# A change to a kernel

A Trainium2 kernel in Tile for eight cores. Each change is traced through the code before it is run; then its result is given, and at the end why.

## The inputs

From the reference program:

~~~python
kernel_name = 'mk_audio_tower_d1_tok_audfeat2048_r4_b63ad5'
~~~

The reference program's inputs, by name, type and shape, before any split over the cores:

~~~text
x: bfloat16 [128, 375, 64]
L0_tok_W: bfloat16 [1024, 512]
L0_tok_b: bfloat16 [512]
L0_tok_g1: bfloat16 [1024]
L0_tok_b1: bfloat16 [1024]
L0_tok_g2: bfloat16 [512]
L0_tok_b2: bfloat16 [512]
L0_attn_Wq: bfloat16 [512, 16, 128]
L0_attn_Wk: bfloat16 [512, 4, 128]
L0_attn_Wv: bfloat16 [512, 4, 128]
L0_attn_Wo: bfloat16 [2048, 512]
L0_ffn_gate_w: bfloat16 [512, 8]
L0_ffn_w1: bfloat16 [8, 512, 448]
L0_ffn_w2: bfloat16 [8, 448, 512]
L0_ffn_w3: bfloat16 [8, 512, 448]
L0_ffn_sw1: bfloat16 [512, 448]
L0_ffn_sw2: bfloat16 [448, 512]
L0_ffn_sw3: bfloat16 [512, 448]
L0_ffn_expert_bias: bfloat16 [8]
~~~

## The kernel

This version passes the check below.

~~~python
from concourse import mybir
import concourse.bass as bass
from concourse.masks import make_identity
from concourse.replica_groups import get_cc_xor_peer_info
F32 = mybir.dt.float32
F32R = mybir.dt.float32r
BF = mybir.dt.bfloat16
ACT = mybir.ActivationFunctionType
ALU = mybir.AluOpType
AX = mybir.AxisListType
NB = 16
NP = 23
NT = NB * NP
TS = [(0, 128), (128, 128), (256, 112)]
H, G, D = 16, 4, 128
E, HID = 8, 448
KB = 1024
EW = 3584 + 2048
def input_shard_spec():
    return {"x": (("core_a", "core_b", "hbm"), None, None)}
def kernel(tc, ins, outs):
    nc = tc.nc
    out = outs[0]
    x = ins["x"]
    with tc.sbuf_pool(name="wexp", bufs=1) as o1, tc.sbuf_pool(name="ovB", bufs=1) as ob, \
         tc.sbuf_pool(name="ovC", bufs=1) as oc, \
         tc.sbuf_pool(name="wts", bufs=1) as wp, tc.sbuf_pool(name="act", bufs=1) as ap, \
         tc.sbuf_pool(name="tmp", bufs=2) as tp:
        nc.scalar.preload_act_table_set("natural_log_exp_and_others")
        xt = [o1.tile([128, 1024], BF, name=f"xt{i}", offset=2 * KB * i) for i in range(3)]
        wtok = o1.tile([128, 8, 512], BF, name="wtok", offset=6 * KB)
        wr = o1.tile([128, 8, 512], F32R, name="wr", offset=14 * KB)
        xT = o1.tile([128, 8, NT], F32R, name="xT", offset=30 * KB)
        qs = [nc.sync, nc.scalar]
        n = 0
        for b in range(NB):
            t0 = b * NP
            while t0 < (b + 1) * NP:
                i = t0 // 128
                t1 = min((b + 1) * NP, (i + 1) * 128)
                p0 = t0 - b * NP
                src = x[b, p0 * 16:(p0 + t1 - t0) * 16, :].rearrange("(p i) f -> p (i f)", i=16)
                qs[n % 2].dma_start(out=xt[i][t0 - i * 128:t1 - i * 128, :], in_=src)
                n += 1
                t0 = t1
            if b == 5:
                vecs = wp.tile([16, 128], BF, name="vecs")
                nc.sync.dma_start(out=vecs[0:8, :], in_=ins["L0_tok_g1"].rearrange("(k p) -> k p", p=128))
                nc.scalar.dma_start(out=vecs[8:16, :], in_=ins["L0_tok_b1"].rearrange("(k p) -> k p", p=128))
        wsrc = ins["L0_tok_W"].rearrange("(k p) h -> p k h", p=128)
        for j in range(4):
            qs[j % 2].dma_start(out=wtok[:, 2 * j:2 * j + 2, :], in_=wsrc[:, 2 * j:2 * j + 2, :])
        bc = o1.tile([128, 3, 512], BF, name="bc", offset=42 * KB)
        for j, nm in enumerate(["L0_tok_b", "L0_tok_g2", "L0_tok_b2"]):
            nc.gpsimd.dma_start(out=bc[:, j, :], in_=ins[nm][:].partition_broadcast(128))
        ebias = wp.tile([128, 8], BF, name="ebias")
        nc.gpsimd.dma_start(out=ebias[:], in_=ins["L0_ffn_expert_bias"][:].partition_broadcast(128))
        wk = ob.tile([128, 4, 512], BF, name="wk", offset=0)
        nc.sync.dma_start(out=wk[:], in_=ins["L0_attn_Wk"].rearrange("(k p) h d -> p k (h d)", p=128))
        wv = ob.tile([128, 4, 512], BF, name="wv", offset=4 * KB)
        nc.sync.dma_start(out=wv[:], in_=ins["L0_attn_Wv"].rearrange("(k p) h d -> p k (h d)", p=128))
        wq = [oc.tile([128, 4, 512], BF, name=f"wq{g}", offset=4 * g * KB) for g in range(G)]
        qsrc = ins["L0_attn_Wq"].rearrange("(k p) h d -> p k (h d)", p=128)
        for g in range(G):
            nc.sync.dma_start(out=wq[g][:], in_=qsrc[:, :, g * 512:(g + 1) * 512])
        wo = [ob.tile([128, 4, 512], BF, name=f"wo{g}", offset=(8 + 4 * g) * KB) for g in range(G)]
        osrc = ins["L0_attn_Wo"].rearrange("(h p) c -> p h c", p=128)
        for g in range(G):
            nc.sync.dma_start(out=wo[g][:], in_=osrc[:, 4 * g:4 * g + 4, :])
        wg = wp.tile([128, 4, 8], BF, name="wg")
        nc.sync.dma_start(out=wg[:], in_=ins["L0_ffn_gate_w"].rearrange("(k p) e -> p k e", p=128))
        def load_ffn(t, s1, s3, s2):
            a = t[:, 0:3584].rearrange("p (k c) -> p k c", k=4)
            c = t[:, 3584:EW].rearrange("p (k c) -> p k c", k=4)
            s1 = s1.rearrange("(k p) h -> p k h", p=128)
            s3 = s3.rearrange("(k p) h -> p k h", p=128)
            nc.sync.dma_start(out=a[:, :, 0:384], in_=s1[:, :, 0:384])
            nc.sync.dma_start(out=a[:, :, 512:896], in_=s3[:, :, 0:384])
            nc.sync.dma_start(out=a[:, :, 384:448], in_=s3[:, :, 384:448])
            nc.sync.dma_start(out=a[:, :, 448:512], in_=s1[:, :, 384:448])
            nc.sync.dma_start(out=c[:, 0:3, :], in_=s2[0:384, :].rearrange("(k p) c -> p k c", p=128))
            nc.sync.dma_start(out=c[0:64, 3, :], in_=s2[384:448, :])
        wsh = wp.tile([128, EW], BF, name="wsh")
        load_ffn(wsh[:], ins["L0_ffn_sw1"], ins["L0_ffn_sw3"], ins["L0_ffn_sw2"])
        ident = wp.tile([128, 128], BF, name="ident")
        make_identity(nc, ident[:])
        identF = wp.tile([128, 128], F32, name="identF")
        nc.gpsimd.tensor_copy(identF[:], ident[:])
        ones = wp.tile([128, 128], BF, name="ones")
        nc.vector.memset(ones[:], 1.0)
        eps6 = wp.tile([128, 1], F32, name="eps6")
        nc.vector.memset(eps6[:], 1e-6)
        eps5 = wp.tile([128, 1], F32, name="eps5")
        nc.vector.memset(eps5[:], 1e-5)
        lnsc = wp.tile([128, 1], F32, name="lnsc")
        nc.vector.memset(lnsc[:], -0.5 * 4.852030263919617)
        iota8 = wp.tile([128, 3, 8], F32, name="iota8")
        nc.gpsimd.iota(iota8[:], pattern=[[0, 3], [1, 8]], base=0, channel_multiplier=0,
                       allow_small_or_imprecise_dtypes=True)
        wgr = wp.tile([128, 4, 8], F32R, name="wgr")
        def rstd_of(var, eps, P, nm):
            r = tp.tile([128, 1], F32, name="rs_" + nm, tag="rstd", bufs=6)
            nc.scalar.activation(r[:P], var, ACT.Ln, bias=eps[:P])
            nc.scalar.activation(r[:P], r[:P], ACT.Exp, scale=-0.5)
            return r
        def stats(src_chunks, P):
            nch = len(src_chunks)
            st = tp.tile([128, nch, 6], F32, name="st", tag=f"st{nch}", bufs=3)
            for j, s in enumerate(src_chunks):
                nc.vector.bn_stats(st[:P, j, :], s)
            mv = tp.tile([128, 2], F32, name="mv", tag="mv", bufs=6)
            nc.vector.bn_aggr(mv[:P], st[:P])
            return mv
        def neg_mean_rstd(mv, r, P):
            nb = tp.tile([128, 1], F32, name="nb", tag="nb", bufs=4)
            nc.vector.tensor_scalar(nb[:P], mv[:P, 0:1], r[:P], -1.0, ALU.mult, ALU.mult)
            return nb
        h1 = [ap.tile([128, 512], F32, name=f"h1_{i}") for i in range(3)]
        OC = 16 * KB
        xqT = oc.tile([128, 4, NT], BF, name="xqT", offset=OC)
        xqP = oc.tile([128, 4, NB, 32], BF, name="xqP", offset=OC + 3 * KB)
        kT = oc.tile([128, G, NT], BF, name="kT", offset=OC + 7 * KB)
        vt = oc.tile([128, 4, 512], BF, name="vt", offset=OC + 10 * KB)
        prob = [oc.tile([92, NB, 32], BF, name=f"prob{g}", offset=OC + (14 + g) * KB) for g in range(G)]
        oT = oc.tile([128, H, NT], BF, name="oT", offset=OC + 18 * KB)
        for g in range(G):
            nc.gpsimd.memset(prob[g][:], 0.0)
        nc.gpsimd.memset(xqP[:], 0.0)
        gb = wp.tile([128, 16], F32, name="gb")
        b1b = o1.tile([128, 8, 128], BF, name="b1b", offset=45 * KB)
        cb = o1.tile([128, 512], F32, name="cb", offset=47 * KB)
        cs = o1.tile([128, 512], F32, name="cs", offset=49 * KB)
        onesr = wp.tile([128, 128], F32R, name="onesr")
        nc.vector.tensor_copy(onesr[:], ones[:])
        with tc.psum_pool(name="ps1", bufs=2) as pp:
            pv_ = pp.tile([128, 16], BF, name="pvec", tag="tr")
            nc.tensor.transpose(pv_[:], vecs[:], ident[0:16, 0:16])
            nc.vector.tensor_copy(gb[:], pv_[:])
            nc.gpsimd.tensor_copy(b1b[:], gb[:, 8:16].unsqueeze(2).to_broadcast([128, 8, 128]))
            for i, (t0, P) in enumerate(TS):
                for q in range(2):
                    ptr = pp.tile([128, 4, 128], BF, name="ptr", tag="tr")
                    for k in range(4):
                        nc.tensor.transpose(ptr[:, k, :P], xt[i][:P, (4 * q + k) * 128:(4 * q + k + 1) * 128], ident[:P, :P])
                    if q:
                        nc.scalar.copy(xT[:, 4:8, t0:t0 + P], ptr[:, :, :P])
                    else:
                        nc.vector.tensor_copy(xT[:, 0:4, t0:t0 + P], ptr[:, :, :P])
            for k in range(8):
                if k % 2:
                    nc.scalar.activation(wr[:, k, :], wtok[:, k, :], ACT.Copy, scale=gb[:, k:k + 1])
                else:
                    nc.vector.tensor_scalar_mul(wr[:, k, :], wtok[:, k, :], gb[:, k:k + 1])
            mva, ra, na = [], [], []
            for i, (t0, P) in enumerate(TS):
                mv = stats([xt[i][:P, 0:512], xt[i][:P, 512:1024]], P)
                ra.append(rstd_of(mv[:P, 1:2], eps6, P, "a"))
                nm = tp.tile([128, 1], F32, name="nma", tag="nma", bufs=3)
                nc.vector.tensor_scalar_mul(nm[:P], mv[:P, 0:1], -1.0)
                na.append(nm)
            pw = []
            pb1 = pp.tile([128, 512], F32, name="pb1", tag="cst", bufs=2)
            for k in range(8):
                nc.tensor.matmul(pb1[:], b1b[:, k, :], wtok[:, k, :], start=(k == 0), stop=(k == 7))
            nc.vector.tensor_add(cb[:], pb1[:], bc[:, 0, :])
            for i, (t0, P) in enumerate(TS):
                ps = pp.tile([128, 512], F32, name="ps", tag="mm", bufs=3)
                for k in range(8):
                    nc.tensor.matmul(ps[:P], xT[:, k, t0:t0 + P], wr[:, k, :], start=(k == 0), stop=(k == 7))
                pw.append(ps)
                if i == 0:
                    pcs = pp.tile([128, 512], F32, name="pcs", tag="cst", bufs=2)
                    for k in range(8):
                        nc.tensor.matmul(pcs[:], onesr[:], wr[:, k, :], start=(k == 0), stop=(k == 7))
                    nc.scalar.copy(cs[:], pcs[:])
            hs, rs, ms = [], [], []
            for i, (t0, P) in enumerate(TS):
                hh = o1.tile([128, 512], F32, name=f"hh{i}", offset=(51 + 2 * i) * KB)
                nc.vector.scalar_tensor_tensor(hh[:P], cs[:P], na[i][:P], pw[i][:P], ALU.mult, ALU.add)
                nc.vector.scalar_tensor_tensor(hh[:P], hh[:P], ra[i][:P], cb[:P], ALU.mult, ALU.add)
                mv = stats([hh[:P]], P)
                rs.append(rstd_of(mv[:P, 1:2], eps6, P, "b"))
                ms.append(mv)
                hs.append(hh)
            xqs = []
            for i, (t0, P) in enumerate(TS):
                hh = hs[i]
                nc.vector.scalar_tensor_tensor(hh[:P], hh[:P], ms[i][:P, 0:1], bc[:P, 1, :], ALU.subtract, ALU.mult)
                nc.vector.scalar_tensor_tensor(h1[i][:P], hh[:P], rs[i][:P], bc[:P, 2, :], ALU.mult, ALU.add)
                mv = stats([h1[i][:P]], P)
                r = rstd_of(mv[:P, 1:2], eps5, P, "c")
                nb = neg_mean_rstd(mv, r, P)
                xq = o1.tile([128, 512], BF, name=f"xq{i}", offset=(57 + i) * KB)
                nc.scalar.activation(xq[:P], h1[i][:P], ACT.Identity, bias=nb[:P], scale=r[:P])
                xqs.append(xq)
                pt2 = pp.tile([128, 4, 128], BF, name="pt2", tag="tr")
                for k in range(4):
                    nc.tensor.transpose(pt2[:, k, :P], xq[:P, k * 128:(k + 1) * 128], ident[:P, :P])
                nc.scalar.copy(xqT[:, :, t0:t0 + P], pt2[:, :, :P])
        wx = o1.tile([128, E, EW], BF, name="wx", offset=0)
        for e in (6, 7, 0, 1, 2, 3, 4, 5):
            load_ffn(wx[:, e, :], ins["L0_ffn_w1"][e], ins["L0_ffn_w3"][e], ins["L0_ffn_w2"][e])
        with tc.psum_pool(name="ps2", bufs=1) as pp:
            def mm_bank():
                return pp.tile([128, 512], F32, name="mmb", tag="mm", bufs=5)
            nc.gpsimd.tensor_copy(xqP[:, :, :, 0:NP], xqT[:].rearrange("p k (b t) -> p k b t", t=NP))
            ks = []
            for g in range(G):
                pk = mm_bank()
                for k in range(4):
                    nc.tensor.matmul(pk[:, :NT], wk[:, k, g * 128:(g + 1) * 128], xqT[:, k, :NT],
                                     start=(k == 0), stop=(k == 3))
                kr = tp.tile([128, NT], BF, name="kr", tag="kr", bufs=2)
                nc.vector.tensor_copy(kr[:], pk[:, :NT])
                ksq = tp.tile([128, NT], BF, name="ksq", tag="ksq", bufs=2)
                nc.scalar.activation(ksq[:], pk[:, :NT], ACT.Square)
                ks.append((kr, ksq))
                pks = mm_bank()
                nc.tensor.matmul(pks[:, :NT], ones[:], ksq[:], start=True, stop=True)
                rk = tp.tile([128, NT], F32, name="rk", tag="rk", bufs=2)
                nc.scalar.activation(rk[:], pks[:, :NT], ACT.Ln, bias=eps6[:], scale=1.0 / 128)
                nc.scalar.activation(rk[:], rk[:], ACT.Exp, scale=-0.5)
                nc.vector.tensor_mul(kT[:, g, :], kr[:], rk[:])
            def emit_v(bb):
                pvv = mm_bank()
                for k in range(4):
                    nc.tensor.matmul(pvv[:], xqP[:, k, 4 * bb:4 * bb + 4, :], wv[:, k, :], start=(k == 0), stop=(k == 3))
                nc.scalar.copy(vt[:, bb, :], pvv[:])
            st_ = {}
            def emit_q(g):
                qT = tp.tile([128, NB, 4, NP], BF, name="qT", tag="qT")
                qsq = tp.tile([128, NB, 4, NP], BF, name="qsq", tag="qsq")
                for hh_ in range(4):
                    pq = mm_bank()
                    for k in range(4):
                        nc.tensor.matmul(pq[:, :NT], wq[g][:, k, hh_ * 128:(hh_ + 1) * 128], xqT[:, k, :NT],
                                         start=(k == 0), stop=(k == 3))
                    pqv = pq[:, :NT].rearrange("p (b t) -> p b t", t=NP)
                    if hh_ == 0:
                        nc.vector.tensor_copy(qT[:, :, hh_, :], pqv)
                    else:
                        nc.scalar.copy(qT[:, :, hh_, :], pqv)
                nc.vector.tensor_mul(qsq[:], qT[:], qT[:])
                st_["q", g] = (qT, qsq)
            def emit_s(g):
                qT, qsq = st_["q", g]
                pS = pp.tile([92, 512], F32, name="pS", tag="S", bufs=2)
                S = pS[:, 0:NT].rearrange("p (b t) -> p b t", t=NP)
                pr = pS[:, NT:NT + NB]
                for b in range(NB):
                    nc.tensor.matmul(S[:, b, :], qT[:, b], kT[:, g, b * NP:(b + 1) * NP],
                                     start=True, stop=True)
                for b in range(NB):
                    nc.tensor.matmul(pr[:, b:b + 1], qsq[:, b], ones[:, 0:1], start=True, stop=True)
                rq = tp.tile([92, NB], F32, name="rq", tag="rq")
                nc.scalar.activation(rq[:], pr, ACT.Ln, bias=eps6[:92], scale=1.0 / 128)
                nc.scalar.activation(rq[:], rq[:], ACT.Exp, bias=lnsc[:92], scale=-0.5)
                mx = tp.tile([92, NB], F32, name="mx", tag="mx")
                nc.vector.reduce_max(mx[:], S, axis=AX.X)
                sc = tp.tile([92, NB, NP], F32, name="sc", tag="sc")
                nc.vector.tensor_sub(sc[:], S, mx[:].unsqueeze(2).to_broadcast([92, NB, NP]))
                nc.vector.tensor_mul(sc[:], sc[:], rq[:].unsqueeze(2).to_broadcast([92, NB, NP]))
                nc.scalar.activation(sc[:], sc[:], ACT.Exp)
                st_["s", g] = sc
            def emit_p(g):
                sc = st_["s", g]
                sm = tp.tile([92, NB], F32, name="sm", tag="sm")
                nc.vector.reduce_sum(sm[:], sc[:], axis=AX.X)
                nc.vector.reciprocal(sm[:], sm[:])
                nc.vector.tensor_mul(prob[g][:, :, 0:NP], sc[:], sm[:].unsqueeze(2).to_broadcast([92, NB, NP]))
            def emit_t(g):
                pT = pp.tile([128, 4, 92], BF, name="pT", tag="pT")
                for bb in range(4):
                    nc.tensor.transpose(pT[:, bb, :], prob[g][:, 4 * bb:4 * bb + 4, :], ident[:92, :92])
                PT = tp.tile([128, 4, 92], BF, name="PT", tag="PT")
                nc.vector.tensor_copy(PT[:], pT[:])
                st_["t", g] = PT
            def emit_pv(g):
                PT = st_["t", g]
                for j in range(4):
                    po = mm_bank()
                    for bb in range(4):
                        nc.tensor.matmul(po[:, bb * 92:(bb + 1) * 92],
                                         vt[32 * j:32 * j + NP, bb, g * 128:(g + 1) * 128],
                                         PT[32 * j:32 * j + NP, bb, :], start=True, stop=True)
                    dst = oT[:, 4 * g:4 * g + 4, :].rearrange("p h (bb j t) -> p j bb h t", j=4, t=NP)[:, j]
                    src = po[:, :NT].rearrange("p (bb h t) -> p bb h t", h=4, t=NP)
                    if j % 2:
                        nc.scalar.copy(dst, src)
                    else:
                        nc.vector.tensor_copy(dst, src)
            emit_q(0)
            emit_v(0)
            emit_v(1)
            emit_s(0)
            emit_q(1)
            emit_v(2)
            emit_v(3)
            emit_s(1)
            emit_p(0)
            emit_q(2)
            emit_t(0)
            emit_s(2)
            emit_p(1)
            emit_pv(0)
            emit_q(3)
            emit_t(1)
            emit_s(3)
            emit_p(2)
            emit_pv(1)
            emit_t(2)
            emit_p(3)
            emit_pv(2)
            emit_t(3)
            emit_pv(3)
        h2 = h1
        xfT = oc.tile([128, 4, NT], BF, name="xfT", offset=0)
        xfR = oc.tile([128, 4, NT], F32R, name="xfR", offset=3 * KB)
        scT = oc.tile([8, NT], BF, name="scT", offset=9 * KB)
        nc.vector.tensor_copy(wgr[:], wg[:])
        sel = oc.tile([8, 8, 128], BF, name="sel", offset=10 * KB)
        nc.vector.tensor_copy(sel[:], ident[0:8, 0:8].unsqueeze(2).to_broadcast([8, 8, 128]))
        lg = ap.tile([128, 3, 8], F32, name="lg")
        nc.vector.memset(lg[:], 0.0)
        wsc = ap.tile([128, 3, 8], BF, name="wsc")
        with tc.psum_pool(name="ps3", bufs=2) as pp:
            pso = []
            def emit_wo(i):
                t0, P = TS[i]
                ps = pp.tile([128, 512], F32, name="pso", tag="mm")
                for h in range(H):
                    nc.tensor.matmul(ps[:P], oT[:, h, t0:t0 + P], wo[h // 4][:, h % 4, :], start=(h == 0), stop=(h == H - 1))
                nc.vector.tensor_add(h2[i][:P], ps[:P], h1[i][:P])
                mv = stats([h2[i][:P]], P)
                r = rstd_of(mv[:P, 1:2], eps5, P, "d")
                xf = tp.tile([128, 512], F32, name="xf", tag="hh", bufs=2)
                nc.vector.tensor_scalar(xf[:P], h2[i][:P], mv[:P, 0:1], r[:P], ALU.subtract, ALU.mult)
                return xf
            def emit_tr(i, xf):
                t0, P = TS[i]
                pt2 = pp.tile([128, 4, 128], F32, name="pt3", tag="tr")
                for k in range(4):
                    nc.tensor.transpose(pt2[:, k, :P], xf[:P, k * 128:(k + 1) * 128], identF[:P, :P])
                nc.vector.tensor_copy(xfT[:, :, t0:t0 + P], pt2[:, :, :P])
                nc.scalar.copy(xfR[:, :, t0:t0 + P], pt2[:, :, :P])
            def emit_gate(i):
                t0, P = TS[i]
                pl = pp.tile([128, 8], F32, name="pl", tag="pl")
                for k in range(4):
                    nc.tensor.matmul(pl[:P], xfR[:, k, t0:t0 + P], wgr[:, k, :], start=(k == 0), stop=(k == 3))
                nc.vector.tensor_copy(lg[:P, i, :], pl[:P])
            x0 = emit_wo(0)
            x1 = emit_wo(1)
            emit_tr(0, x0)
            x2 = emit_wo(2)
            emit_tr(1, x1)
            emit_gate(0)
            emit_gate(1)
            emit_tr(2, x2)
            emit_gate(2)
            def sm_tile(nm, w=8):
                return tp.tile([128, 3, w], F32, name=nm, tag=nm, bufs=1)
            def b8(t):
                return t[:].to_broadcast([128, 3, 8])
            nm = sm_tile("nm", 1)
            nc.vector.tensor_reduce(nm[:], lg[:], axis=AX.X, op=ALU.max)
            se = sm_tile("se")
            nc.vector.tensor_sub(se[:], lg[:], b8(nm))
            nc.scalar.activation(se[:], se[:], ACT.Exp)
            ssum = sm_tile("ssum", 1)
            nc.vector.reduce_sum(ssum[:], se[:], axis=AX.X)
            nc.vector.reciprocal(ssum[:], ssum[:])
            nc.vector.tensor_mul(se[:], se[:], b8(ssum))
            sb_ = sm_tile("sb_")
            nc.vector.tensor_add(sb_[:], se[:], ebias[:].unsqueeze(1).to_broadcast([128, 3, 8]))
            picks = []
            for rnd in range(2):
                m = sm_tile(f"m{rnd}", 1)
                nc.vector.tensor_reduce(m[:], sb_[:], axis=AX.X, op=ALU.max)
                eq = sm_tile(f"eq{rnd}")
                nc.vector.tensor_tensor(eq[:], sb_[:], b8(m), ALU.is_lt)
                nc.vector.scalar_tensor_tensor(eq[:], eq[:], 16.0, iota8[:], ALU.mult, ALU.add)
                ix = sm_tile(f"ix{rnd}", 1)
                nc.vector.tensor_reduce(ix[:], eq[:], axis=AX.X, op=ALU.min)
                oh = sm_tile(f"oh{rnd}")
                nc.vector.tensor_tensor(oh[:], iota8[:], b8(ix), ALU.is_equal)
                picks.append(oh)
                if rnd == 0:
                    nc.vector.scalar_tensor_tensor(sb_[:], oh[:], -1e30, sb_[:], ALU.mult, ALU.add)
            msk = sm_tile("msk")
            nc.vector.tensor_add(msk[:], picks[0][:], picks[1][:])
            nc.vector.tensor_mul(wsc[:], se[:], msk[:])
            pst = pp.tile([8, 3, 128], BF, name="pst", tag="pst", bufs=1)
            for i, (t0, P) in enumerate(TS):
                nc.tensor.transpose(pst[:, i, :P], wsc[:P, i, :], ident[:P, :P])
                nc.vector.tensor_copy(scT[:, t0:t0 + P], pst[:, i, :P])
        mine = oc.tile([128, 3, 512], BF, name="mine", offset=12 * KB)
        nc.gpsimd.memset(mine[96:128, 2, :], 0.0)
        every = ob.tile([128, 8, 3, 512], BF, name="every", offset=0)
        hT = oc.tile([128, 9, 4, NT], BF, name="hT", offset=OC)
        with tc.psum_pool(name="ps4", bufs=1) as pp:
            for e in range(-1, E):
                wt = wsh[:] if e < 0 else wx[:, e, :]
                a = wt[:, 0:3584].rearrange("p (k c) -> p k c", k=4)
                if e < 0:
                    src = xfT
                else:
                    src = tp.tile([128, 4, NT], BF, name="xs", tag="qT")
                    pb = pp.tile([128, 512], F32, name="pb", tag="mm", bufs=6)
                    nc.tensor.matmul(pb[:, :NT], sel[:, e, :], scT[:], start=True, stop=True)
                    nc.vector.tensor_tensor(src[:], xfT[:], pb[:, :NT].unsqueeze(1).to_broadcast([128, 4, NT]), ALU.mult)
                hv = hT[:, e + 1]
                for m in range(4):
                    if m < 3:
                        pa = pp.tile([128, 512], F32, name="pa", tag="mm", bufs=6)
                        pg = pp.tile([128, 512], F32, name="pg", tag="mm", bufs=6)
                        for w, pw in ((0, pa), (1, pg)):
                            for k in range(4):
                                nc.tensor.matmul(pw[:, :NT], a[:, k, w * 512 + m * 128:w * 512 + (m + 1) * 128], src[:, k, :],
                                                 start=(k == 0), stop=(k == 3))
                        sl = tp.tile([128, NT], BF, name="sl", tag="sl", bufs=3)
                        nc.scalar.activation(sl[:], pa[:, :NT], ACT.Silu)
                        nc.vector.tensor_mul(hv[:, m, :], sl[:], pg[:, :NT])
                    else:
                        pa = pp.tile([128, 512], F32, name="pa", tag="mm", bufs=6)
                        for k in range(4):
                            nc.tensor.matmul(pa[:, :NT], a[:, k, 384:512], src[:, k, :],
                                             start=(k == 0), stop=(k == 3))
                        sl = tp.tile([128, NT], BF, name="sl", tag="sl", bufs=3)
                        nc.scalar.activation(sl[0:64, :], pa[64:128, :NT], ACT.Silu)
                        nc.vector.tensor_mul(hv[0:64, m, :], sl[0:64, :], pa[0:64, :NT])
            for i, (t0, P) in enumerate(TS):
                py = pp.tile([128, 512], F32, name="py", tag="py", bufs=2)
                for e in range(-1, E):
                    wt = wsh[:] if e < 0 else wx[:, e, :]
                    c = wt[:, 3584:EW].rearrange("p (k c) -> p k c", k=4)
                    for k in range(4):
                        hi = 64 if k == 3 else 128
                        nc.tensor.matmul(py[:P], hT[0:hi, e + 1, k, t0:t0 + P], c[0:hi, k, :],
                                         start=(e < 0 and k == 0), stop=(e == E - 1 and k == 3))
                nc.vector.tensor_add(mine[:P, i, :], py[:P], h2[i][:P])
        of = out.rearrange("(r b) p c -> r (b p) c", r=8)
        with tc.collective(replica_groups=[list(range(8))], shared_outs=[every[:]], sems=3) as cc:
            for arm in tc.SwitchCoreId([mybir.EngineType.Pool]):
                rank = arm.logical % 8
                if rank != 0:
                    info = get_cc_xor_peer_info(arm.logical, rank, node_id_4=arm.node_id_4)
                    for i, (t0, P) in enumerate(TS):
                        cc.remote_dma(every[:, rank, i, :], mine[:, i, :], remote_sem=cc.sems[i],
                                      pid=info.peer_pid, routing_id=info.peer_routing_id,
                                      dma_engine_mask=info.peer_dma_mask)
                else:
                    cc.wait_entry_barrier(synchronizes=[every[:]])
                    need = sum(bin(get_cc_xor_peer_info(arm.logical + r, r, node_id_4=arm.node_id_4).peer_dma_mask).count("1")
                               for r in range(1, 8))
                    for i, (t0, P) in enumerate(TS):
                        nc.gpsimd.dma_start(out=of[0, t0:t0 + P, :], in_=mine[:P, i, :])
                        cc.wait_inc(cc.sems[i], need, acquire=[every[:, :, i, :]])
                        nc.gpsimd.dma_start(out=of[1:8, t0:t0 + P, :].rearrange("r p c -> p r c"), in_=every[:P, 1:8, i, :])
~~~

## The check

Each version is built for the chip and then run in the instruction-level simulator with its race detector on. The run must end, and the outputs must be finite and agree with the reference within bounds. A version can fail by a data race, a semaphore race, a deadlock, NaN or inf, wrong values, a read of memory that it has not written, or a refusal by the build. The simulator fills memory that was never written with NaN and refuses most reads of bytes that still belong to an earlier tile. Tile gives a tile its slot at its first write; tiles of one tag take their slots in the order in which the code first writes them, while other ready work may be reordered; a deadlock over slots is found when the kernel is built.

## Change 1, to the kernel above

~~~diff
--- before.py
+++ after.py
@@ -31,27 +31,34 @@
         wtok = o1.tile([128, 8, 512], BF, name="wtok", offset=6 * KB)
         wr = o1.tile([128, 8, 512], F32R, name="wr", offset=14 * KB)
         xT = o1.tile([128, 8, NT], F32R, name="xT", offset=30 * KB)
-        qs = [nc.sync, nc.scalar]
-        n = 0
+        def load_x(q, i, row, b0, nb, p0, np_):
+            src = x[b0:b0 + nb, p0 * 16:(p0 + np_) * 16, :].rearrange("b (p i) f -> b p (i f)", i=16)
+            dst = xt[i][row:row + nb * np_, :]
+            if nb == 1:
+                q.dma_start(out=dst, in_=src[0])
+            else:
+                q.dma_start(out=dst.rearrange("(b p) f -> b p f", p=np_), in_=src)
+        vecs = wp.tile([16, 128], BF, name="vecs")
+        brow = wp.tile([1, 512], BF, name="brow")
+        pieces = []
         for b in range(NB):
             t0 = b * NP
             while t0 < (b + 1) * NP:
                 i = t0 // 128
                 t1 = min((b + 1) * NP, (i + 1) * 128)
-                p0 = t0 - b * NP
-                src = x[b, p0 * 16:(p0 + t1 - t0) * 16, :].rearrange("(p i) f -> p (i f)", i=16)
-                qs[n % 2].dma_start(out=xt[i][t0 - i * 128:t1 - i * 128, :], in_=src)
-                n += 1
+                pieces.append((i, t0 - i * 128, b, 1, t0 - b * NP, t1 - t0))
                 t0 = t1
-            if b == 5:
-                vecs = wp.tile([16, 128], BF, name="vecs")
-                nc.sync.dma_start(out=vecs[0:8, :], in_=ins["L0_tok_g1"].rearrange("(k p) -> k p", p=128))
-                nc.scalar.dma_start(out=vecs[8:16, :], in_=ins["L0_tok_b1"].rearrange("(k p) -> k p", p=128))
+        nc.sync.dma_start(out=vecs[0:8, :], in_=ins["L0_tok_g1"].rearrange("(k p) -> k p", p=128))
+        nc.scalar.dma_start(out=vecs[8:16, :], in_=ins["L0_tok_b1"].rearrange("(k p) -> k p", p=128))
+        for j, pc in enumerate(pieces):
+            load_x((nc.sync, nc.scalar)[j % 2] if j < 10 else nc.gpsimd, *pc)
         wsrc = ins["L0_tok_W"].rearrange("(k p) h -> p k h", p=128)
+        qs = [nc.sync, nc.scalar]
         for j in range(4):
             qs[j % 2].dma_start(out=wtok[:, 2 * j:2 * j + 2, :], in_=wsrc[:, 2 * j:2 * j + 2, :])
-        bc = o1.tile([128, 3, 512], BF, name="bc", offset=42 * KB)
-        for j, nm in enumerate(["L0_tok_b", "L0_tok_g2", "L0_tok_b2"]):
+        nc.scalar.dma_start(out=brow[:], in_=ins["L0_tok_b"].rearrange("(o h) -> o h", o=1))
+        bc = o1.tile([128, 2, 512], BF, name="bc", offset=42 * KB)
+        for j, nm in enumerate(["L0_tok_g2", "L0_tok_b2"]):
             nc.gpsimd.dma_start(out=bc[:, j, :], in_=ins[nm][:].partition_broadcast(128))
         ebias = wp.tile([128, 8], BF, name="ebias")
         nc.gpsimd.dma_start(out=ebias[:], in_=ins["L0_ffn_expert_bias"][:].partition_broadcast(128))
@@ -127,95 +134,102 @@
             nc.gpsimd.memset(prob[g][:], 0.0)
         nc.gpsimd.memset(xqP[:], 0.0)
         gb = wp.tile([128, 16], F32, name="gb")
-        b1b = o1.tile([128, 8, 128], BF, name="b1b", offset=45 * KB)
-        cb = o1.tile([128, 512], F32, name="cb", offset=47 * KB)
-        cs = o1.tile([128, 512], F32, name="cs", offset=49 * KB)
-        onesr = wp.tile([128, 128], F32R, name="onesr")
-        nc.vector.tensor_copy(onesr[:], ones[:])
-        with tc.psum_pool(name="ps1", bufs=2) as pp:
-            pv_ = pp.tile([128, 16], BF, name="pvec", tag="tr")
+        gbr = wp.tile([128, 8, 2], F32R, name="gbr")
+        pick1 = wp.tile([1, 2], BF, name="pick1")
+        nc.vector.memset(pick1[:], 0.0)
+        nc.vector.memset(pick1[:, 1:2], 1.0)
+        cs = o1.tile([2, 512], F32R, name="cs", offset=47 * KB)
+        with tc.psum_pool(name="ps1", bufs=1) as pp:
+            pv_ = pp.tile([128, 16], BF, name="pvec", tag="sm", bufs=2)
             nc.tensor.transpose(pv_[:], vecs[:], ident[0:16, 0:16])
             nc.vector.tensor_copy(gb[:], pv_[:])
-            nc.gpsimd.tensor_copy(b1b[:], gb[:, 8:16].unsqueeze(2).to_broadcast([128, 8, 128]))
+            nc.vector.tensor_copy(gbr[:], pv_[:].rearrange("p (t k) -> p k t", t=2))
+            mx_, ep_ = [], []
             for i, (t0, P) in enumerate(TS):
                 for q in range(2):
-                    ptr = pp.tile([128, 4, 128], BF, name="ptr", tag="tr")
+                    ptr = pp.tile([128, 4, 128], BF, name="ptr", tag="tr", bufs=3)
                     for k in range(4):
                         nc.tensor.transpose(ptr[:, k, :P], xt[i][:P, (4 * q + k) * 128:(4 * q + k + 1) * 128], ident[:P, :P])
-                    if q:
-                        nc.scalar.copy(xT[:, 4:8, t0:t0 + P], ptr[:, :, :P])
-                    else:
-                        nc.vector.tensor_copy(xT[:, 0:4, t0:t0 + P], ptr[:, :, :P])
+                    for k in range(4):
+                        kk = 4 * q + k
+                        if k % 2:
+                            nc.scalar.activation(xT[:, kk, t0:t0 + P], ptr[:, k, :P], ACT.Copy, scale=gb[:, kk:kk + 1])
+                        else:
+                            nc.vector.tensor_scalar_mul(xT[:, kk, t0:t0 + P], ptr[:, k, :P], gb[:, kk:kk + 1])
+                mv = stats([xt[i][:P, 0:512], xt[i][:P, 512:1024]], P)
+                ms = tp.tile([128, 2], F32, name="ms", tag="ms", bufs=3)
+                nc.vector.tensor_scalar_mul(ms[:P, 0:1], mv[:P, 0:1], -1.0)
+                nc.scalar.activation(ms[:P, 1:2], mv[:P, 1:2], ACT.Ln, bias=eps6[:P])
+                nc.scalar.activation(ms[:P, 1:2], ms[:P, 1:2], ACT.Exp, scale=0.5)
+                epb = tp.tile([128, 1], F32, name="epb", tag="epb", bufs=3)
+                nc.vector.tensor_scalar(epb[:P], mv[:P, 1:2], 1e-6, 1e-6, ALU.add, ALU.mult)
+                ep_.append(epb)
+                pm = pp.tile([2, 128], F32, name="pm", tag="sm", bufs=2)
+                nc.tensor.transpose(pm[:, :P], ms[:P, :], identF[:P, :P])
+                al = tp.tile([2, 128], F32R, name="al", tag="al", bufs=3)
+                nc.vector.tensor_copy(al[:, :P], pm[:, :P])
+                mx_.append(al)
             for k in range(8):
                 if k % 2:
-                    nc.scalar.activation(wr[:, k, :], wtok[:, k, :], ACT.Copy, scale=gb[:, k:k + 1])
+                    nc.scalar.copy(wr[:, k, :], wtok[:, k, :])
                 else:
-                    nc.vector.tensor_scalar_mul(wr[:, k, :], wtok[:, k, :], gb[:, k:k + 1])
-            mva, ra, na = [], [], []
-            for i, (t0, P) in enumerate(TS):
-                mv = stats([xt[i][:P, 0:512], xt[i][:P, 512:1024]], P)
-                ra.append(rstd_of(mv[:P, 1:2], eps6, P, "a"))
-                nm = tp.tile([128, 1], F32, name="nma", tag="nma", bufs=3)
-                nc.vector.tensor_scalar_mul(nm[:P], mv[:P, 0:1], -1.0)
-                na.append(nm)
+                    nc.vector.tensor_copy(wr[:, k, :], wtok[:, k, :])
+            pcs = pp.tile([2, 512], F32, name="pcs", tag="sm", bufs=2)
             pw = []
-            pb1 = pp.tile([128, 512], F32, name="pb1", tag="cst", bufs=2)
-            for k in range(8):
-                nc.tensor.matmul(pb1[:], b1b[:, k, :], wtok[:, k, :], start=(k == 0), stop=(k == 7))
-            nc.vector.tensor_add(cb[:], pb1[:], bc[:, 0, :])
             for i, (t0, P) in enumerate(TS):
                 ps = pp.tile([128, 512], F32, name="ps", tag="mm", bufs=3)
                 for k in range(8):
-                    nc.tensor.matmul(ps[:P], xT[:, k, t0:t0 + P], wr[:, k, :], start=(k == 0), stop=(k == 7))
+                    if i == 0:
+                        nc.tensor.matmul(pcs[:], gbr[:, k, :], wr[:, k, :], start=(k == 0), stop=False)
+                    nc.tensor.matmul(ps[:P], xT[:, k, t0:t0 + P], wr[:, k, :], start=(k == 0), stop=False)
+                if i == 0:
+                    nc.tensor.matmul(pcs[:], pick1[:], brow[:], start=False, stop=True)
+                    nc.scalar.copy(cs[:], pcs[:])
                 pw.append(ps)
-                if i == 0:
-                    pcs = pp.tile([128, 512], F32, name="pcs", tag="cst", bufs=2)
-                    for k in range(8):
-                        nc.tensor.matmul(pcs[:], onesr[:], wr[:, k, :], start=(k == 0), stop=(k == 7))
-                    nc.scalar.copy(cs[:], pcs[:])
+            for i, (t0, P) in enumerate(TS):
+                nc.tensor.matmul(pw[i][:P], mx_[i][:, :P], cs[:], start=False, stop=True)
             hs, rs, ms = [], [], []
             for i, (t0, P) in enumerate(TS):
+                mv = stats([pw[i][:P]], P)
+                r = tp.tile([128, 1], F32, name="rs_b", tag="rstd", bufs=6)
+                nc.scalar.activation(r[:P], mv[:P, 1:2], ACT.Ln, bias=ep_[i][:P])
+                nc.scalar.activation(r[:P], r[:P], ACT.Exp, scale=-0.5)
                 hh = o1.tile([128, 512], F32, name=f"hh{i}", offset=(51 + 2 * i) * KB)
-                nc.vector.scalar_tensor_tensor(hh[:P], cs[:P], na[i][:P], pw[i][:P], ALU.mult, ALU.add)
-                nc.vector.scalar_tensor_tensor(hh[:P], hh[:P], ra[i][:P], cb[:P], ALU.mult, ALU.add)
-                mv = stats([hh[:P]], P)
-                rs.append(rstd_of(mv[:P, 1:2], eps6, P, "b"))
-                ms.append(mv)
-                hs.append(hh)
-            xqs = []
-            for i, (t0, P) in enumerate(TS):
-                hh = hs[i]
-                nc.vector.scalar_tensor_tensor(hh[:P], hh[:P], ms[i][:P, 0:1], bc[:P, 1, :], ALU.subtract, ALU.mult)
-                nc.vector.scalar_tensor_tensor(h1[i][:P], hh[:P], rs[i][:P], bc[:P, 2, :], ALU.mult, ALU.add)
+                nc.vector.scalar_tensor_tensor(hh[:P], pw[i][:P], mv[:P, 0:1], bc[:P, 0, :], ALU.subtract, ALU.mult)
+                nc.vector.scalar_tensor_tensor(h1[i][:P], hh[:P], r[:P], bc[:P, 1, :], ALU.mult, ALU.add)
                 mv = stats([h1[i][:P]], P)
                 r = rstd_of(mv[:P, 1:2], eps5, P, "c")
                 nb = neg_mean_rstd(mv, r, P)
                 xq = o1.tile([128, 512], BF, name=f"xq{i}", offset=(57 + i) * KB)
                 nc.scalar.activation(xq[:P], h1[i][:P], ACT.Identity, bias=nb[:P], scale=r[:P])
-                xqs.append(xq)
-                pt2 = pp.tile([128, 4, 128], BF, name="pt2", tag="tr")
+                pt2 = pp.tile([128, 4, 128], BF, name="pt2", tag="tr", bufs=3)
                 for k in range(4):
                     nc.tensor.transpose(pt2[:, k, :P], xq[:P, k * 128:(k + 1) * 128], ident[:P, :P])
                 nc.scalar.copy(xqT[:, :, t0:t0 + P], pt2[:, :, :P])
-        wx = o1.tile([128, E, EW], BF, name="wx", offset=0)
-        for e in (6, 7, 0, 1, 2, 3, 4, 5):
-            load_ffn(wx[:, e, :], ins["L0_ffn_w1"][e], ins["L0_ffn_w3"][e], ins["L0_ffn_w2"][e])
+        h2 = h1
+        xfT = oc.tile([128, 4, NT], BF, name="xfT", offset=0)
+        xfR = oc.tile([128, 4, NT], F32R, name="xfR", offset=3 * KB)
         with tc.psum_pool(name="ps2", bufs=1) as pp:
             def mm_bank():
-                return pp.tile([128, 512], F32, name="mmb", tag="mm", bufs=5)
-            nc.gpsimd.tensor_copy(xqP[:, :, :, 0:NP], xqT[:].rearrange("p k (b t) -> p k b t", t=NP))
+                return pp.tile([128, 512], F32, name="mmb", tag="mm", bufs=4)
+            nc.vector.tensor_copy(xqP[:, :, :, 0:NP], xqT[:].rearrange("p k (b t) -> p k b t", t=NP))
             ks = []
             for g in range(G):
                 pk = mm_bank()
                 for k in range(4):
                     nc.tensor.matmul(pk[:, :NT], wk[:, k, g * 128:(g + 1) * 128], xqT[:, k, :NT],
                                      start=(k == 0), stop=(k == 3))
-                kr = tp.tile([128, NT], BF, name="kr", tag="kr", bufs=2)
+                kr = o1.tile([128, NT], BF, name=f"kr{g}", offset=60 * KB + g * 736)
                 nc.vector.tensor_copy(kr[:], pk[:, :NT])
-                ksq = tp.tile([128, NT], BF, name="ksq", tag="ksq", bufs=2)
+                ksq = o1.tile([128, NT], BF, name=f"ksq{g}", offset=63 * KB + g * 736)
                 nc.scalar.activation(ksq[:], pk[:, :NT], ACT.Square)
                 ks.append((kr, ksq))
-                pks = mm_bank()
+            wx = o1.tile([128, E, EW], BF, name="wx", offset=0)
+            for e in (6, 7, 0, 1, 2, 3, 4, 5):
+                load_ffn(wx[:, e, :], ins["L0_ffn_w1"][e], ins["L0_ffn_w3"][e], ins["L0_ffn_w2"][e])
+            def emit_k2(g):
+                kr, ksq = ks[g]
+                pks = pp.tile([128, 512], F32, name="pks", tag="S", bufs=1)
                 nc.tensor.matmul(pks[:, :NT], ones[:], ksq[:], start=True, stop=True)
                 rk = tp.tile([128, NT], F32, name="rk", tag="rk", bufs=2)
                 nc.scalar.activation(rk[:], pks[:, :NT], ACT.Ln, bias=eps6[:], scale=1.0 / 128)
@@ -236,7 +250,7 @@
                         nc.tensor.matmul(pq[:, :NT], wq[g][:, k, hh_ * 128:(hh_ + 1) * 128], xqT[:, k, :NT],
                                          start=(k == 0), stop=(k == 3))
                     pqv = pq[:, :NT].rearrange("p (b t) -> p b t", t=NP)
-                    if hh_ == 0:
+                    if hh_ % 2 == 0:
                         nc.vector.tensor_copy(qT[:, :, hh_, :], pqv)
                     else:
                         nc.scalar.copy(qT[:, :, hh_, :], pqv)
@@ -244,7 +258,7 @@
                 st_["q", g] = (qT, qsq)
             def emit_s(g):
                 qT, qsq = st_["q", g]
-                pS = pp.tile([92, 512], F32, name="pS", tag="S", bufs=2)
+                pS = pp.tile([92, 512], F32, name="pS", tag="S", bufs=1)
                 S = pS[:, 0:NT].rearrange("p (b t) -> p b t", t=NP)
                 pr = pS[:, NT:NT + NB]
                 for b in range(NB):
@@ -269,7 +283,7 @@
                 nc.vector.reciprocal(sm[:], sm[:])
                 nc.vector.tensor_mul(prob[g][:, :, 0:NP], sc[:], sm[:].unsqueeze(2).to_broadcast([92, NB, NP]))
             def emit_t(g):
-                pT = pp.tile([128, 4, 92], BF, name="pT", tag="pT")
+                pT = pp.tile([128, 4, 92], BF, name="pT", tag="mm", bufs=4)
                 for bb in range(4):
                     nc.tensor.transpose(pT[:, bb, :], prob[g][:, 4 * bb:4 * bb + 4, :], ident[:92, :92])
                 PT = tp.tile([128, 4, 92], BF, name="PT", tag="PT")
@@ -289,33 +303,61 @@
                         nc.scalar.copy(dst, src)
                     else:
                         nc.vector.tensor_copy(dst, src)
+            pso = [pp.tile([128, 512], F32, name=f"pso{i}", tag=f"wo{i}", bufs=1) for i in range(3)]
+            def emit_wo(g, i):
+                t0, P = TS[i]
+                for h in range(4 * g, 4 * g + 4):
+                    nc.tensor.matmul(pso[i][:P], oT[:, h, t0:t0 + P], wo[g][:, h % 4, :], start=(h == 0), stop=(h == H - 1))
+            emit_k2(0)
             emit_q(0)
+            emit_k2(1)
             emit_v(0)
             emit_v(1)
+            emit_k2(2)
+            emit_v(2)
+            emit_v(3)
+            emit_k2(3)
             emit_s(0)
             emit_q(1)
-            emit_v(2)
-            emit_v(3)
+            emit_p(0)
             emit_s(1)
-            emit_p(0)
+            emit_t(0)
             emit_q(2)
-            emit_t(0)
+            emit_pv(0)
+            emit_p(1)
             emit_s(2)
-            emit_p(1)
-            emit_pv(0)
+            emit_t(1)
             emit_q(3)
-            emit_t(1)
+            emit_pv(1)
+            emit_p(2)
             emit_s(3)
-            emit_p(2)
-            emit_pv(1)
             emit_t(2)
+            for i in range(3):
+                emit_wo(0, i)
+            emit_pv(2)
             emit_p(3)
-            emit_pv(2)
+            for i in range(3):
+                emit_wo(1, i)
             emit_t(3)
+            for i in range(2):
+                emit_wo(2, i)
             emit_pv(3)
-        h2 = h1
-        xfT = oc.tile([128, 4, NT], BF, name="xfT", offset=0)
-        xfR = oc.tile([128, 4, NT], F32R, name="xfR", offset=3 * KB)
+            emit_wo(2, 2)
+            xfs = []
+            for i, (t0, P) in enumerate(TS):
+                emit_wo(3, i)
+            for i, (t0, P) in enumerate(TS):
+                nc.vector.tensor_add(h2[i][:P], pso[i][:P], h1[i][:P])
+                mv = stats([h2[i][:P]], P)
+                r = rstd_of(mv[:P, 1:2], eps5, P, "d")
+                xf = tp.tile([128, 512], F32, name="xf", tag="hh", bufs=2)
+                nc.vector.tensor_scalar(xf[:P], h2[i][:P], mv[:P, 0:1], r[:P], ALU.subtract, ALU.mult)
+                pt2 = mm_bank()
+                p4 = pt2[:].rearrange("p (k t) -> p k t", k=4)
+                for k in range(4):
+                    nc.tensor.transpose(p4[:, k, :P], xf[:P, k * 128:(k + 1) * 128], identF[:P, :P])
+                nc.vector.tensor_copy(xfT[:, :, t0:t0 + P], p4[:, :, :P])
+                nc.scalar.copy(xfR[:, :, t0:t0 + P], p4[:, :, :P])
         scT = oc.tile([8, NT], BF, name="scT", offset=9 * KB)
         nc.vector.tensor_copy(wgr[:], wg[:])
         sel = oc.tile([8, 8, 128], BF, name="sel", offset=10 * KB)
@@ -323,41 +365,41 @@
         lg = ap.tile([128, 3, 8], F32, name="lg")
         nc.vector.memset(lg[:], 0.0)
         wsc = ap.tile([128, 3, 8], BF, name="wsc")
-        with tc.psum_pool(name="ps3", bufs=2) as pp:
-            pso = []
-            def emit_wo(i):
-                t0, P = TS[i]
-                ps = pp.tile([128, 512], F32, name="pso", tag="mm")
-                for h in range(H):
-                    nc.tensor.matmul(ps[:P], oT[:, h, t0:t0 + P], wo[h // 4][:, h % 4, :], start=(h == 0), stop=(h == H - 1))
-                nc.vector.tensor_add(h2[i][:P], ps[:P], h1[i][:P])
-                mv = stats([h2[i][:P]], P)
-                r = rstd_of(mv[:P, 1:2], eps5, P, "d")
-                xf = tp.tile([128, 512], F32, name="xf", tag="hh", bufs=2)
-                nc.vector.tensor_scalar(xf[:P], h2[i][:P], mv[:P, 0:1], r[:P], ALU.subtract, ALU.mult)
-                return xf
-            def emit_tr(i, xf):
-                t0, P = TS[i]
-                pt2 = pp.tile([128, 4, 128], F32, name="pt3", tag="tr")
+        mine = oc.tile([128, 3, 512], BF, name="mine", offset=12 * KB)
+        nc.gpsimd.memset(mine[96:128, 2, :], 0.0)
+        every = ob.tile([128, 8, 3, 512], BF, name="every", offset=0)
+        hT = oc.tile([128, 9, 4, NT], BF, name="hT", offset=OC)
+        with tc.psum_pool(name="ps4", bufs=1) as pp:
+            def ffn_in(e, src, c0, c1):
+                n = c1 - c0
+                wt = wsh[:] if e < 0 else wx[:, e, :]
+                a = wt[:, 0:3584].rearrange("p (k c) -> p k c", k=4)
+                hv = hT[:, e + 1]
+                for m in range(4):
+                    pa = pp.tile([128, 512], F32, name="pa", tag="mm", bufs=5)
+                    sl = tp.tile([128, NT], BF, name="sl", tag="sl", bufs=3)
+                    if m < 3:
+                        pg = pp.tile([128, 512], F32, name="pg", tag="mm", bufs=5)
+                        for w, pw in ((0, pa), (1, pg)):
+                            for k in range(4):
+                                nc.tensor.matmul(pw[:, :n], a[:, k, w * 512 + m * 128:w * 512 + (m + 1) * 128], src[:, k, c0:c1],
+                                                 start=(k == 0), stop=(k == 3))
+                        nc.scalar.activation(sl[:, :n], pa[:, :n], ACT.Silu)
+                        nc.vector.tensor_mul(hv[:, m, c0:c1], sl[:, :n], pg[:, :n])
+                    else:
+                        for k in range(4):
+                            nc.tensor.matmul(pa[:, :n], a[:, k, 384:512], src[:, k, c0:c1],
+                                             start=(k == 0), stop=(k == 3))
+                        nc.scalar.activation(sl[0:64, :n], pa[64:128, :n], ACT.Silu)
+                        nc.vector.tensor_mul(hv[0:64, m, c0:c1], sl[0:64, :n], pa[0:64, :n])
+            pl = pp.tile([128, 3, 8], F32, name="pl", tag="pl")
+            for i, (t0, P) in enumerate(TS):
                 for k in range(4):
-                    nc.tensor.transpose(pt2[:, k, :P], xf[:P, k * 128:(k + 1) * 128], identF[:P, :P])
-                nc.vector.tensor_copy(xfT[:, :, t0:t0 + P], pt2[:, :, :P])
-                nc.scalar.copy(xfR[:, :, t0:t0 + P], pt2[:, :, :P])
-            def emit_gate(i):
-                t0, P = TS[i]
-                pl = pp.tile([128, 8], F32, name="pl", tag="pl")
-                for k in range(4):
-                    nc.tensor.matmul(pl[:P], xfR[:, k, t0:t0 + P], wgr[:, k, :], start=(k == 0), stop=(k == 3))
-                nc.vector.tensor_copy(lg[:P, i, :], pl[:P])
-            x0 = emit_wo(0)
-            x1 = emit_wo(1)
-            emit_tr(0, x0)
-            x2 = emit_wo(2)
-            emit_tr(1, x1)
-            emit_gate(0)
-            emit_gate(1)
-            emit_tr(2, x2)
-            emit_gate(2)
+                    nc.tensor.matmul(pl[:P, i, :], xfR[:, k, t0:t0 + P], wgr[:, k, :], start=(k == 0), stop=(k == 3))
+                nc.vector.tensor_copy(lg[:P, i, :], pl[:P, i, :])
+                if i == 1:
+                    ffn_in(-1, xfT, 0, 256)
+            ffn_in(-1, xfT, 256, NT)
             def sm_tile(nm, w=8):
                 return tp.tile([128, 3, w], F32, name=nm, tag=nm, bufs=1)
             def b8(t):
@@ -390,45 +432,16 @@
             msk = sm_tile("msk")
             nc.vector.tensor_add(msk[:], picks[0][:], picks[1][:])
             nc.vector.tensor_mul(wsc[:], se[:], msk[:])
-            pst = pp.tile([8, 3, 128], BF, name="pst", tag="pst", bufs=1)
+            pst = pp.tile([8, 3, 128], BF, name="pst", tag="pl")
             for i, (t0, P) in enumerate(TS):
                 nc.tensor.transpose(pst[:, i, :P], wsc[:P, i, :], ident[:P, :P])
                 nc.vector.tensor_copy(scT[:, t0:t0 + P], pst[:, i, :P])
-        mine = oc.tile([128, 3, 512], BF, name="mine", offset=12 * KB)
-        nc.gpsimd.memset(mine[96:128, 2, :], 0.0)
-        every = ob.tile([128, 8, 3, 512], BF, name="every", offset=0)
-        hT = oc.tile([128, 9, 4, NT], BF, name="hT", offset=OC)
-        with tc.psum_pool(name="ps4", bufs=1) as pp:
-            for e in range(-1, E):
-                wt = wsh[:] if e < 0 else wx[:, e, :]
-                a = wt[:, 0:3584].rearrange("p (k c) -> p k c", k=4)
-                if e < 0:
-                    src = xfT
-                else:
-                    src = tp.tile([128, 4, NT], BF, name="xs", tag="qT")
-                    pb = pp.tile([128, 512], F32, name="pb", tag="mm", bufs=6)
-                    nc.tensor.matmul(pb[:, :NT], sel[:, e, :], scT[:], start=True, stop=True)
-                    nc.vector.tensor_tensor(src[:], xfT[:], pb[:, :NT].unsqueeze(1).to_broadcast([128, 4, NT]), ALU.mult)
-                hv = hT[:, e + 1]
-                for m in range(4):
-                    if m < 3:
-                        pa = pp.tile([128, 512], F32, name="pa", tag="mm", bufs=6)
-                        pg = pp.tile([128, 512], F32, name="pg", tag="mm", bufs=6)
-                        for w, pw in ((0, pa), (1, pg)):
-                            for k in range(4):
-                                nc.tensor.matmul(pw[:, :NT], a[:, k, w * 512 + m * 128:w * 512 + (m + 1) * 128], src[:, k, :],
-                                                 start=(k == 0), stop=(k == 3))
-                        sl = tp.tile([128, NT], BF, name="sl", tag="sl", bufs=3)
-                        nc.scalar.activation(sl[:], pa[:, :NT], ACT.Silu)
-                        nc.vector.tensor_mul(hv[:, m, :], sl[:], pg[:, :NT])
-                    else:
-                        pa = pp.tile([128, 512], F32, name="pa", tag="mm", bufs=6)
-                        for k in range(4):
-                            nc.tensor.matmul(pa[:, :NT], a[:, k, 384:512], src[:, k, :],
-                                             start=(k == 0), stop=(k == 3))
-                        sl = tp.tile([128, NT], BF, name="sl", tag="sl", bufs=3)
-                        nc.scalar.activation(sl[0:64, :], pa[64:128, :NT], ACT.Silu)
-                        nc.vector.tensor_mul(hv[0:64, m, :], sl[0:64, :], pa[0:64, :NT])
+            for e in range(E):
+                src = tp.tile([128, 4, NT], BF, name="xs", tag="qT")
+                pb = pp.tile([128, 512], F32, name="pb", tag="mm", bufs=5)
+                nc.tensor.matmul(pb[:, :NT], sel[:, e, :], scT[:], start=True, stop=True)
+                nc.vector.tensor_tensor(src[:], xfT[:], pb[:, :NT].unsqueeze(1).to_broadcast([128, 4, NT]), ALU.mult)
+                ffn_in(e, src, 0, NT)
             for i, (t0, P) in enumerate(TS):
                 py = pp.tile([128, 512], F32, name="py", tag="py", bufs=2)
                 for e in range(-1, E):
~~~

### Trace

1. Hunks in order.
- Inputs: `load_x` and `pieces`; `vecs` and `brow` hoisted; `bc` shrinks to two rows.
- First stage: `gbr`, `pick1` and a two-row `cs` replace `b1b`, `cb` and `onesr`; ps1 has tags `sm`, `tr`, `mm`.
- LN2 reads PSUM `pw` directly, with `ep_` as its epsilon.
- ps2: `mm` 4, `S` 1, `wo0..2`. `kr` and `ksq` move into `o1` at 60 KB and 63 KB. `wx` is written before `emit_k2`. The emit order is new, and Wo accumulates per g.
- ps3 goes away. ps4 holds the gate, routing, the shared expert in two column ranges, and the experts.

2. Loads. For b=5, t0=115 and t1=min(138,128)=128, giving piece (0,115,5,1,0,13); next comes (1,0,5,1,13,10). In `load_x`, `src` is `[1,13,1024]` and `src[0]` fits `xt[0][115:128]`. The `nb == 1` branch is always taken. The last piece ends at row 112 of `xt[2]`, which is the P used there. All rows that are read get written. `vecs` rows 0:8 hold g1 and 8:16 hold b1, both before the transpose.

3. LN1 algebra. The old value was rstd·(x·gW − mean·colsum) + b1W + b. The new PSUM is x·g·W + (−mean)·cs0 + std·cs1. `gbr` is `"p (t k) -> p k t"`, so column 0 is g1 and column 1 is b1. `pick1`=[0,1] adds `brow` to row 1 only. So cs0 = g·W, cs1 = b1·W+b, and PSUM = h/rstd. LN2 of h with eps equals LN2 of PSUM with eps·(var+1e-6), which is `epb`: `1e-6, 1e-6, ALU.add, ALU.mult`. The `Exp` with `scale=0.5` of Ln(var+eps) gives std. Values agree.

4. Operands of that stage. `ms[:P,:]` has both columns written before its transpose. `pm` is F32 from F32 through `identF`. `al` and `cs` are both F32R with K=2, both starting at partition 0. The `pick1`/`brow` matmul is BF with K=1, into the same two-row output as the F32R matmuls before it. The moving size is 512, one bank. VectorE reads one PSUM operand in each `scalar_tensor_tensor`, the other tensor being `bc` in SBUF. `gb[:, kk:kk+1]` is a legal pointer scalar.

5. PSUM groups of that stage. The banks are sm 2 + tr 3 + mm 3 = 8. Is any group's `has_written` state disturbed by interleaving `pcs` with `ps`? They are in different banks; the Trainium skill's PSUM page ties the cleared bits to the bank and quadrants of the output. Each `ps` opens at k=0 and takes its last matmul later with `start=False`, with no other start in that bank. Three `ps` tiles live in three slots. The `sm` tag runs pv_, pm0, pm1, pm2, pcs; each is read by instructions that need no later `sm` tile.

6. Rotating SBUF tiles: `al` and `epb` each have three tiles alive and bufs=3. `ms` the tile has bufs=3; the list named `ms` comes after its last use. `rstd` has 6 slots and short lives.

7. `o1` layout in stage one: xT ends at 30 KB + 11776 B = 41.5 KB; bc 42–44; cs 47–49; hh 51–57; xq 57–60. kr runs 61440 to 64384 and ksq 64512 to 67456. No overlap among them, and 736 is a multiple of 32.

8. `wx` covers 0 to 90112 B, so kr and ksq lie under it. Expert 5 occupies 56320 to 67584, which contains both. In code order `load_ffn(wx...)` precedes `emit_k2`, which reads `kr` and `ksq`. Could the weights land before those reads, or lock up? A tile's release depends on all its accessors, the later ones in `emit_k2` included, and `wx` gets its place at its first write. So the DMAs wait for the K tiles. For a cycle, `emit_k2` would have to need something behind those DMAs. It needs `ones`, `pks`, `rk` and `kT`, with work on TensorE, ScalarE and VectorE; the DMAs sit on sync alone, and no later sync DMA feeds attention. The wait is one-way. How an `offset=` overlap is ordered inside the builder is not printed, so some doubt stays.

9. ps2: mm 4 + S 1 + three wo = 8 banks. The single S slot runs pks0..3, pS0..3. pks is read only by the Ln of `rk`; pS by `rq`, `mx` and `sc`. For `sc` with two slots: sc(2) needs `emit_p(0)`, which is earlier; sc(3) needs `emit_p(1)`, also earlier. qT(2) needs `emit_s(0)`; qT(3) needs `emit_s(1)`; PT(2) needs `emit_pv(0)`; PT(3) needs `emit_pv(1)`. All come earlier in the code, so no slot cycle forms. In `mm`, every tile (pk, pq, pvv, pT, po, pt2) is evacuated by a copy or square that waits on no later `mm` tile.

10. Names before use: all `emit_k2` calls precede `emit_s(0)`, so kT is full. `emit_v(0..3)` precede `emit_pv(0)`. Wo: `emit_wo(0)` follows pv(0); `emit_wo(1)` follows pv(1); `emit_wo(2, …)` is called only after `emit_pv(2)`; `emit_wo(3)` follows `emit_pv(3)`. Each `pso[i]` starts at h=0 and stops at h=15 in its own bank.

11. `xfT` and `xfR` at oc 0–8.75 KB lie over wq0..2; their first write follows all four `emit_q`. `hT` at 16–41.9 KB overlaps oT and the attention tiles, and is written only after `emit_wo(3, 2)`. `mine` at 12–15 KB lies over wq3, which is finished. `sel` and `scT` sit between.

12. ps4: mm 5 + pl 1 + py 2 = 8. The `pl` groups for i=0,1,2 open one after another, each complete before the next, in separate columns; clearing bits leaves earlier data. The copies to `lg` share the bank with the next matmul and are serialised by the bank-level tracking. `pst` takes the `pl` slot after the last `lg` copy. `ffn_in(-1, xfT, 0, 256)` then (256, 368) fills all of `hT[:,0]`; for m=3 only rows 0:64 are written and only `0:hi` is read. Experts e=0..7 fill `hT[:, 1..8]`.

13. Space: the two K tags leave `tp` (2944 B); `al` adds 1536 B and `brow` 1 KB, while `onesr` frees 512 B. There is no real growth.

14. Weighing. No fault was found. The riskiest access is the `emit_k2` read of `kr` and `ksq` beneath `wx`; the release, which waits for every accessor, closes it, with sync holding nothing that attention needs. A slot deadlock or stale read there is the main alternative. The forecast is a pass.

Verdict before the run: it passes the check (chance of passing: 77 in 100).

### Result

The version passed the check.

## Why change 1 passed

A near version read memory that it had not written, or went out of bounds:

~~~text
concourse.bass_interp.WorkerFailure: Worker process crashed during simulation: 1 (exit code 1), 2 (exit code 1), 3 (exit code 1), 4 (exit code 1), 5 (exit code 1), 6 (exit code 1), 7 (exit code 1), 8 (exit code 1)
Worker 1 raised ValueError: xt0_113: access pattern [[23552, 5], [1, 23552]] at element offset 0, with 2-byte elements, spans bytes [0, 47104) of each partition, counted from the tensor's first byte there, but the tensor's bytes there are [0, 2048). On trn2 a run past the end does not wrap into the next partition: it lands on whatever is allocated after the tensor in the same one. Keep the access inside the tensor, or allocate one tensor that covers the whole range
[cut]
~~~

From that version to this one:

~~~diff
--- before.py
+++ after.py
@@ -41,13 +41,16 @@
         vecs = wp.tile([16, 128], BF, name="vecs")
         brow = wp.tile([1, 512], BF, name="brow")
-        load_x(nc.sync, 0, 0, 0, 5, 0, 23)
-        load_x(nc.scalar, 0, 115, 5, 1, 0, 13)
-        nc.scalar.dma_start(out=vecs[0:8, :], in_=ins["L0_tok_g1"].rearrange("(k p) -> k p", p=128))
-        load_x(nc.sync, 1, 10, 6, 5, 0, 23)
+        pieces = []
+        for b in range(NB):
+            t0 = b * NP
+            while t0 < (b + 1) * NP:
+                i = t0 // 128
+                t1 = min((b + 1) * NP, (i + 1) * 128)
+                pieces.append((i, t0 - i * 128, b, 1, t0 - b * NP, t1 - t0))
+                t0 = t1
+        nc.sync.dma_start(out=vecs[0:8, :], in_=ins["L0_tok_g1"].rearrange("(k p) -> k p", p=128))
         nc.scalar.dma_start(out=vecs[8:16, :], in_=ins["L0_tok_b1"].rearrange("(k p) -> k p", p=128))
-        load_x(nc.scalar, 1, 0, 5, 1, 13, 10)
-        load_x(nc.sync, 2, 20, 12, 4, 0, 23)
-        load_x(nc.scalar, 1, 125, 11, 1, 0, 3)
-        load_x(nc.scalar, 2, 0, 11, 1, 3, 20)
+        for j, pc in enumerate(pieces):
+            load_x((nc.sync, nc.scalar)[j % 2] if j < 10 else nc.gpsimd, *pc)
         wsrc = ins["L0_tok_W"].rearrange("(k p) h -> p k h", p=128)
         qs = [nc.sync, nc.scalar]
~~~

It could most easily have broken in the loads of `x`. The near version called `load_x(nc.sync, 0, 0, 0, 5, 0, 23)`, so nb=5 took `dst.rearrange("(b p) f -> b p f", p=np_)` on the SBUF tile `xt[0]`. That view should place 115 rows. An SBUF operand takes its partitions from dim 0 alone, and later dims run along one partition.

The message shows the result, `[[23552, 5], [1, 23552]]`: 23 rows of 1024 elements became one run of 23552 elements, or 47104 bytes, against the 2048 bytes the tensor has in each partition. The rule is in the message and in the Trainium skill's DMA page.

In this version every entry comes from `pieces.append((i, t0 - i * 128, b, 1, t0 - b * NP, t1 - t0))`, so nb is 1. `load_x` then runs `q.dma_start(out=dst, in_=src[0])` on a plain row slice. The faulty `else` still stands but is never reached.

The second risk, `wx` laid over `kr` and `ksq` before `emit_k2` reads them, also held: the tiles' release waits for those reads, and the sync queue carries nothing attention needs afterwards.

The trace in hindsight. The forecast was right. Step 2 decided the near version's fault: it found the `nb == 1` branch always taken, though it did not remark that the other branch would misaddress SBUF, and step 14 ranked the `wx` overlap above it. Recounted: the split at 115 and 128, the end row 112, expert 5 at 56320 to 67584 bytes over `kr` and `ksq` (61440 to 67456), and eight banks in each of ps1, ps2 and ps4. At least two details are false, and neither of these touches the verdict. Step 1 calls `brow` hoisted, but it is a new tile. Step 4 says that each `scalar_tensor_tensor` reads one PSUM operand, but only the first does, through `pw[i]`; the second reads `hh` and `bc`, both in SBUF. Step 8 rested on builder handling of `offset=` overlaps that is not printed; the passing run settles that doubt for the build and the simulator. The same placement on a chip is not run.

To carry over. When a change batches several row groups into one DMA, check the SBUF side: a view of whole rows that splits the partition dim, as in `(b p) f -> b p f`, can become a long run inside a partition. Check also whether any caller reaches that branch.
